# A change to a kernel

A Trainium2 kernel in Tile. Each change is traced through the code before it is run; then its result is given, and at the end why.

## The inputs

From the reference program:

~~~python
kernel_name = 'mk_conv_seq_d4_conv_nchw128_e1eb27'
~~~

The reference program's inputs, by name, type and shape:

~~~text
x: float32 [4, 128, 64, 64]
L0_conv_q_w: float32 [128, 128]
L0_conv_q_b: float32 [128]
L0_conv_v_w: float32 [128, 128]
L0_conv_v_b: float32 [128]
L0_conv_lw1_w: float32 [32, 128]
L0_conv_lw1_b: float32 [32]
L0_conv_lw2_w: float32 [1, 32]
L0_conv_lw2_b: float32 [1]
L0_conv_bw1_w: float32 [32, 128]
L0_conv_bw1_b: float32 [32]
L0_conv_bw2_w: float32 [1, 32]
L0_conv_bw2_b: float32 [1]
L0_conv_lin_w: float32 [128, 128, 3, 3]
L0_conv_lin_b: float32 [128]
L1_conv_W_in: float32 [128, 256]
L1_conv_K_conv: float32 [128, 1, 3, 3]
L1_conv_b_conv: float32 [128]
L1_conv_gamma: float32 [128]
L1_conv_beta: float32 [128]
L1_conv_W_dt: float32 [128, 136]
L1_conv_b_dt: float32 [136]
L1_conv_W_dtr: float32 [8, 128]
L1_conv_b_dtr: float32 [128]
L1_conv_A_log: float32 [128, 64]
L1_conv_D_param: float32 [128]
L1_conv_W_out: float32 [128, 128]
L2_conv_Wf: float32 [1, 128]
L2_conv_bf: float32 [1]
L2_conv_Wg: float32 [1, 128]
L2_conv_bg: float32 [1]
L2_conv_Wh: float32 [128, 128]
L2_conv_bh: float32 [128]
L3_conv_Win: float32 [512, 128]
L3_conv_conv_w: float32 [256, 1, 4]
L3_conv_conv_b: float32 [256]
L3_conv_Wx: float32 [40, 256]
L3_conv_Wdt: float32 [256, 8]
L3_conv_bdt: float32 [256]
L3_conv_A_log: float32 [256, 16]
L3_conv_D: float32 [256]
L3_conv_Wout: float32 [128, 256]
L3_conv_gn_w: float32 [128]
L3_conv_gn_b: float32 [128]
~~~

## The kernel

This version passes the check below. Parts that the changes do not touch are left out, as marked.

~~~python
from contextlib import ExitStack
import concourse.bass as bass
import concourse.tile as tile
from concourse import mybir
# ... lines 5 to 11 stand in the diff
PSUM = bass.MemoryType.PSUM
DRAM = bass.MemoryType.DRAM
P = 128
IMG = 64
L = IMG * IMG
PADW = IMG + 2
NB = 512
# ... lines 19 to 22 left out
class Queue:
    def __init__(self):
        self.run, self.runs = [], []
    def __len__(self):
        return len(self.run) + sum(len(r) for r in self.runs)
    def add(self, *runs):
        self.runs += [list(r) for r in runs]
    def first(self, *runs):
        self.runs[:0] = [list(r) for r in runs]
    def step(self):
        if not self.run:
            self.run = self.runs.pop(0)
        self.run.pop(0)()
    def steps(self, left):
        for _ in range(-(-len(self) // left)):
            self.step()
# ... lines 39 to 46 left out
class Net:
    def __init__(self, ctx, tc, ins, out):
        self.tc, self.nc, self.ins, self.out = tc, tc.nc, ins, out
        self.B = ins["x"].shape[0]
        self.const = ctx.enter_context(tc.tile_pool(name="const", bufs=1))
        dram = ctx.enter_context(tc.tile_pool(name="dram", bufs=1, space=DRAM))
        self.x3 = dram.tile([P, self.B * L], F32, name="x3", tag="x3")
        self.T = 1024
        self.c1 = dram.tile([ins["A_log"].shape[1], L], F32, name="c1", tag="c1")
        self.c3 = dram.tile([ins["A_log3"].shape[2], 2, self.T], F32, name="c3", tag="c3")
        self.x1 = dram.tile([P, L], F32, name="x1", tag="x1")
        self.norms = dram.tile([1, L], F32, name="norms", tag="norms")
        self.y3 = dram.tile([P, self.B * L], F32, name="y3", tag="y3")
        self.shared()
    def pool(self, name, bufs, psum=False):
        if psum:
            return self.tc.tile_pool(name=name, bufs=bufs, space=PSUM)
        return self.tc.tile_pool(name=name, bufs=bufs)
    def load(self, pool, name, src, shape=None):
# ... lines 66 to 81 left out
    def row_sum(self, pool, src, n, tag):
        part = pool.tile([P, n // IMG], F32, name=f"{tag}p", tag=f"{tag}p")
# ... lines 84 to 125 left out
    def shared(self):
        nc, const = self.nc, self.const
        self.ident = const.tile([P, P], F32, name="ident", tag="ident")
        make_identity(nc, self.ident)
# ... lines 130 to 135 left out
    def weights012(self, pool):
# ... lines 137 to 144 left out
        M = self.ins["lw1_wT"].shape[1]
        self.w1_T = pool.tile([P, 2 * M], F32, name="w1_T", tag="w1_T")
        self.w1_b = pool.tile([2 * M, 1], F32, name="w1_b", tag="w1_b")
        self.w2 = pool.tile([2 * M, 2], F32, name="w2", tag="w2")
        nc.vector.memset(self.w2, 0.0)
        for i, n in enumerate(("lw", "bw")):
            r = slice(i * M, (i + 1) * M)
            nc.sync.dma_start(out=self.w1_T[:, r], in_=self.ins[f"{n}1_wT"])
            nc.sync.dma_start(out=self.w1_b[r, :], in_=self.ins[f"{n}1_b"])
            nc.sync.dma_start(out=self.w2[r, i : i + 1], in_=self.ins[f"{n}2_wT"])
# ... lines 155 to 158 left out
        self.quarter = pool.tile([P, 1], F32, name="quarter", tag="quarter")
        nc.vector.memset(self.quarter, 1.0 / 32)
        self.A1 = self.neg_exp(pool, "A1", self.A_log, [P, self.A_log.shape[1]])
# ... lines 162 to 172 stand in the diff
        self.b_cd = pool.tile([NS + R, 1], F32, name="b_cd", tag="b_cd")
        nc.sync.dma_start(out=self.b_cd[0:NS, :], in_=self.ins["b_dt_bc"][NS : 2 * NS, :])
        nc.sync.dma_start(out=self.b_cd[NS:, :], in_=self.ins["b_dt_r"])
        self.W_dtr2 = pool.tile([P, P], F32, name="W_dtr2", tag="W_dtr2")
        nc.sync.dma_start(out=self.W_dtr2[NS : NS + R, :], in_=self.ins["W_dtr"])
        self.diagD1 = self.diagonals(pool, "diagD1", self.D_param, 1)[:, 0, :]
        self.W_inc = pool.tile([P, P], F32, name="W_inc", tag="W_inc")
        mean = pool.tile([P, 1], F32, name="W_mean", tag="W_mean")
# ... lines 181 to 188 stand in the diff
        NT = L // P
        U = NT // 2
        S = NCH * U
        LAG = U + 2
        with self.pool("l0", 1) as big, self.pool("l0t", 2) as tmp, self.pool("l0a", LAG + 3) as ap, \
# ... lines 194 to 198 left out
            def misc(name, rows=P):
                return ps1.tile([rows, NB], F32, name=name, tag="misc")
            def row(name, bufs=2, rows=P):
                return tmp.tile([rows, NB], F32, name=name, tag=name, bufs=bufs)
            def pair():
                return ps2.tile([P, 2, NB], F32, name="lg", tag="lg")
            for c in range(NCH):
                s = bass.ts(c, NB)
                xq = row("xq")
                nc.sync.dma_start(out=xq, in_=self.ins["x"][b, :, s])
# ... lines 209 to 211 left out
                nc.scalar.activation(q, ps[:, 0, :], AF.Identity, bias=self.q_b)
                sq = row("y")
                nc.gpsimd.tensor_tensor(sq, q, q, ALU.mult)
                nc.tensor.matmul(ps[:, 1, :], self.ones, sq, start=True, stop=True)
                own = row("own")
                nc.scalar.activation(own, ps[:, 1, :], AF.Sqrt)
                nc.sync.dma_start(out=self.norms[:, s], in_=own[0:1, :])
                inv = row("z")
                nc.vector.tensor_scalar(inv, own, 1e-4, None, ALU.max)
# ... lines 221 to 223 left out
                ps = misc("v_ps").rearrange("p (a b) -> p a b", b=P)
                for i in range(4):
                    nc.tensor.matmul(ps[:, i, :], xq[:, bass.ts(i, P)], self.v_wT, start=True, stop=True)
                nc.vector.tensor_tensor(
                    vT[:, 4 * c : 4 * c + 4, :], ps,
                    self.v_b.unsqueeze(1).to_broadcast([P, 4, P]), ALU.add,
                )
            kbar = tmp.tile([P, 1], F32, name="kbar", tag="kbar")
# ... lines 232 to 235 left out
            queue = Queue()
# ... lines 237 to 246 left out
                    def go():
                        held["ps"] = misc("th_ps", rows)
                        pe.matmul(held["ps"], lhsT, held[key], start=True, stop=True)
# ... lines 250 to 268 left out
                    dve.tensor_tensor(bound[c], held["own"], ncut[c], ALU.add)
                    dve.scalar_tensor_tensor(bound[c], bound[c], 0.0, held["own"], ALU.max, ALU.mult)
# ... lines 271 to 320 left out
                def a():
                    held["z"] = row("z", 2)
                    act.copy(held["z"], zs.pop(c))
# ... lines 324 to 352 left out
            def convolved(c):
                s = bass.ts(c, NB)
                def taps(kh):
                    def go():
                        if kh == 0:
                            held["cv"] = misc("conv_ps")
                            held["res"] = row("xq")
                            sp.dma_start(out=held["res"], in_=self.ins["x"][b, :, s])
                        self.conv_row(pe, held["cv"], self.lin_wT, ypad, c, kh)
                    return go
# ... lines 363 to 365 left out
                def add():
                    dve.scalar_tensor_tensor(held["y"], held["y"], 0.2, held["y"], ALU.mult, ALU.max)
                    dve.tensor_tensor(held["y"], held["y"], held["res"], ALU.add)
                    sp.dma_start(out=self.x1[:, s], in_=held["y"])
# ... lines 370 to 376 left out
            for i in range(S + LAG + 2):
# ... lines 378 to 388 left out
                if i in due:
                    d = due.pop(i)
                    image(d)
                    if d:
                        queue.add(convolved(d - 1))
                    if d == NCH - 1:
                        queue.add(convolved(d))
# ... lines 396 to 399 left out
                if 0 < i <= S:
# ... lines 401 to 403 left out
                    if i % U == 0:
# ... lines 405 to 407 left out
                        queue.first(held_run)
                if i < S and m == 1 and c + 1 < NCH:
                    queue.add(thresholds(c + 1))
                if queue:
                    queue.steps(max(U - 4 - m, 1) if m < U - 3 else 1)
            queue.steps(1)
    def scan_stream(self, pools, blocks, side):
        pe, dve, act, pool, sp = self.pinned()
        rows, tmp, psd, pst = pools
        G = 2
        items = [(k, n) for k in range(len(blocks)) for n in range(blocks[k].NS)]
        W = self.T
        db, da, p, h, crow, total = {}, {}, {}, {}, {}, {}
        def spread(i):
            if i >= len(items):
# ... lines 423 to 432 stand in the diff
            k, n = items[i]
            B = blocks[k]
            da[i] = tmp.tile([P, W], F32, name="da", tag="da")
            act.activation(da[i], B.delta, AF.Exp, scale=B.decay[:, n : n + 1])
        def load(i):
# ... lines 438 to 440 left out
            t = rows.tile([P, G, W], F32, name="crow", tag="crow")
            from_ = blocks[k].c_rows[n : n + G, :]
            sp.dma_start(out=t, in_=from_.unsqueeze(0).to_broadcast([P, G, W]))
            for g in range(G):
                crow[i + g] = t[:, g, :]
        def summed(i):
            k, n = items[i]
            B = blocks[k]
            if n == 0:
                total[k] = pst.tile([P, W], F32, name="total", tag="total")
                for j in range(W // NB):
                    s = bass.ts(j, NB)
                    pe.matmul(total[k][:, s], B.diag_d, B.u[:, s], start=True, stop=False)
            for j in range(W // NB):
                s = bass.ts(j, NB)
                pe.matmul(total[k][:, s], self.ident, p[i][:, s], start=False, stop=(n == B.NS - 1))
            del p[i]
        def carried(i):
            k, n = items[i]
            B = blocks[k]
            act.copy(B.carry[:, n : n + 1], h[i][:, B.at : B.at + 1])
# ... lines 462 to 467 left out
        for i, (k, n) in enumerate(items):
            B = blocks[k]
            spread(i + 1)
            decayed(i + 2)
            dve.tensor_tensor(db[i], B.du, db[i], ALU.mult)
            if n == 1 and k:
                blocks[k - 1].done(total.pop(k - 1))
            h[i] = tmp.tile([P, W], F32, name="h", tag="h")
            dve.tensor_tensor_scan(
                h[i][:, B.way], da[i][:, B.way], db[i][:, B.way], B.carry[:, n : n + 1], ALU.mult, ALU.add,
            )
            del da[i], db[i]
            p[i] = tmp.tile([P, W], F32, name="p", tag="p")
# ... lines 481 to 487 left out
        summed(len(items) - 1)
        carried(len(items) - 1)
        blocks[-1].done(total.pop(len(blocks) - 1))
# ... lines 491 to 512 stand in the diff
        x = pool.tile([P, L], F32, name=f"x_{b}", tag="x")
        for c in range(NCH):
            s = bass.ts(c, NB)
            self.nc.sync.dma_start(out=x[:, s], in_=self.x1[:, s])
        return x
    def layer1(self, x):
        nc = self.nc
        NS = self.A_log.shape[1]
        W = self.T
        R = self.W_dtr.shape[0]
        pe, dve, act, pool, sp = self.pinned()
# ... lines 524 to 530 stand in the diff
            dve.memset(carry, 0.0)
            diag1 = self.diagonals(big, "diag1", self.K_conv, 9)
            xc = big.tile([P, L], F32, name="xc", tag="xc")
            cpad = self.padded_image(big, "cpad")
            self.exp_tables(act)
# ... lines 536 to 542 stand in the diff
                B.way, B.at = slice(None), W - 1
                B.c_rows = self.c1[:, bass.ts(w, W)]
                held = {}
                def begin():
# ... lines 547 to 553 stand in the diff
                    def a(c):
                        def go():
                            held["ps"] = misc("u0_ps")
                            pe.matmul(held["ps"], self.W_inc, x[:, o(c)], start=True, stop=True)
                        return go
                    def b(c):
# ... lines 560 to 566 stand in the diff
                    def d(half):
                        def go():
                            if half == 0:
                                held["var"] = misc("var_ps")
                            for t in range(half * N // 2, (half + 1) * N // 2):
                                pe.matmul(
                                    held["var"][:, t : t + 1], held["sq"][:, bass.ts(t, P)], self.mean_c[:, 0:1],
                                    start=True, stop=True,
                                )
                        return go
                    def e():
                        held["rs"] = tmp.tile([P, N], F32, name="rs", tag="rs")
                        act.activation(held["rs"], held["var"][:, 0:N], AF.Sqrt, bias=self.eps)
# ... lines 580 to 582 left out
                    def g(c):
                        def go():
                            held["rs", c] = misc("rs_ps")
                            for t in range(NB // P):
                                m = c * NB // P + t
                                pe.matmul(
                                    held["rs", c][:, bass.ts(t, P)], held["rs"][:, m : m + 1].to_broadcast([P, P]),
                                    self.ident, start=True, stop=True,
                                )
                        return go
                    def h():
                        for c in range(C):
                            s = bass.ts(c, NB)
                            dve.tensor_tensor(B.u[:, s], B.u[:, s], held["rs", c], ALU.mult)
                        dve.tensor_scalar(B.u, B.u, self.gamma, self.beta, ALU.mult, ALU.add)
                    steps = []
# ... lines 599 to 646 stand in the diff
                    queue.first(
                        [lambda c=c: finish_a(w * C + c) for c in range(C)] + [lambda c=c: finish_b(w * C + c) for c in range(C)]
                    )
                B.done = done
                return B, runs
            outs = {}
            def finish_a(c):
                outs[c] = misc("o_ps")
# ... lines 655 to 658 left out
            def image(c):
                def a():
                    outs["x"] = misc("xc_ps")
                    pe.matmul(outs["x"], self.W_in[:, P : 2 * P], x[:, bass.ts(c, NB)], start=True, stop=True)
                def b():
                    act.copy(
                        cpad[:, 1 + c * ROWS : 1 + (c + 1) * ROWS, 1 : 1 + IMG],
                        outs["x"].rearrange("p (a b) -> p a b", b=IMG),
                    )
                return [a, b]
            def depthwise(cs):
                steps = []
                def taps(c, kh):
                    def go():
                        if kh == 0:
                            outs["dw", c] = misc("dw_ps")
                        self.conv_row(pe, outs["dw", c], diag1, cpad, c, kh)
                    return go
                for c in cs:
                    steps += [taps(c, kh) for kh in range(3)]
                def silu():
                    for c in cs:
                        act.activation(xc[:, bass.ts(c, NB)], outs["dw", c], AF.Silu, bias=self.b_conv)
                    self.exp_tables(act)
# ... lines 683 to 686 left out
                return steps + [silu, times]
            blocks, runs = [], []
            for w in range(NW):
# ... lines 690 to 698 stand in the diff
                        queue.add(*[image(c) for c in range(NCH)])
# ... lines 700 to 706 stand in the diff
    def layer2(self, b, x):
        nc = self.nc
        NT = L // P
        with self.pool("l2", 1) as big, self.pool("l2t", 2) as tmp, self.pool("l2e", 3) as ep:
# ... lines 711 to 716 left out
            with self.pool("l2p", 4, True) as ps4:
                for c in range(NCH):
                    s = bass.ts(c, NB)
                    ps = ps4.tile([P, NB], F32, name="g_ps", tag="misc")
                    nc.tensor.matmul(ps, self.wg_rep, x[:, s], start=True, stop=True)
                    nc.scalar.activation(g[:, s], ps, AF.Identity, bias=self.bg)
                    nc.vector.tensor_reduce(gx[:, 0, c : c + 1], g[:, s], AX.X, ALU.max)
                    nc.vector.tensor_reduce(gx[:, 1, c : c + 1], g[:, s], AX.X, ALU.min)
                for t in range(NT):
                    ps = ps4.tile([P, NB], F32, name="h_ps", tag="misc")
# ... lines 727 to 734 left out
            with self.pool("l2a", 1, True) as ps1:
                accs = [ps1.tile([P, NB], F32, name=f"acc{c}", tag=f"acc{c}") for c in range(NCH)]
                for t in range(NT):
                    e = ep.tile([P, L], F32, name="e", tag="e")
                    z = tmp.tile([P, 1], F32, name="z", tag="z")
                    nc.scalar.activation(
                        e, g, AF.Exp, bias=ntop[:, t : t + 1], scale=fcol[:, t : t + 1], accum_out=z,
# ... lines 742 to 746 left out
                for c in range(NCH):
                    s = bass.ts(c, NB)
                    o = tmp.tile([P, NB], F32, name="o", tag="o")
                    nc.vector.tensor_tensor(o, accs[c], x[:, s], ALU.add)
                    nc.sync.dma_start(out=self.x3[:, b * L + c * NB : b * L + (c + 1) * NB], in_=o)
    def weights3(self, pool):
        nc = self.nc
        self.load_all(pool, [
            "WinT", "conv_b", "WdtT", "bdt", "A_log3", "D3", "WoutT", "gn_w", "gn_b",
        ])
        self.J = self.A_log3.shape[1]
        self.NS3 = self.A_log3.shape[2]
        self.K3 = self.ins["conv_w"].shape[0]
        J, NS = self.J, self.NS3
        R = self.WdtT.shape[0]
        E = J * P
        self.A3 = self.neg_exp(pool, "A3", self.A_log3, [P, J, NS])
        self.Wk = pool.tile([P, self.K3, E], F32, name="Wk", tag="Wk")
        for i in range(self.K3):
            nc.sync.dma_start(out=self.Wk[:, i, :], in_=self.ins["conv_w"][i : i + 1, :].to_broadcast([P, E]))
# ... lines 767 to 779 stand in the diff
        nc.vector.memset(self.group, 0.0)
        for g in range(P // G):
            nc.vector.memset(self.group[g * G : (g + 1) * G, g * G : (g + 1) * G], 1.0 / (G * L))
    def layer3(self):
        nc = self.nc
        T, N = self.T, self.B * L
# ... lines 786 to 792 stand in the diff
            J, NS, H = self.J, self.NS3, self.K3 - 1
            R = self.WdtT.shape[0]
            E = J * P
            NT = N // T
            recon = big.tile([P, L], F32, name="recon", tag="recon")
            carries = {}
            for forward in (True, False):
# ... lines 800 to 806 stand in the diff
                return scr.tile([P, T], F32, name=name, tag="s")
            class Chunk:
                pass
            def fetch(K):
                lo = K.ch * T
                K.xt = work.tile([P, T + H], F32, name="xt", tag="xt")
                first, end = (lo - H, lo + T) if K.forward else (lo, lo + T + H)
                a, z = max(first, 0), min(end, N)
                if a > first:
                    dve.memset(K.xt[:, 0 : a - first], 0.0)
# ... lines 817 to 822 stand in the diff
                def begin():
                    K.u = work.tile([P, J, T], F32, name="u", tag="u")
# ... lines 825 to 853 stand in the diff
                                act.activation(K.u[:, j, s], held["u", c], AF.Silu, bias=self.conv_b[:, j : j + 1])
                            else:
# ... lines 856 to 926 stand in the diff
                        for c in range(C):
                            act.copy(t[:, bass.ts(c, NB)], held[c])
                        sp.dma_start(out=self.y3[:, lo : lo + T], in_=t)
                    else:
                        at = lo % L
# ... lines 932 to 938 stand in the diff
            def finish(b):
                M = L // T
                held = {}
                def small(name, n=1):
                    return tmp.tile([P, n], F32, name=name, tag=name, bufs=1)
                def sums(m):
                    def go():
                        if m == 0:
                            held["sum"] = small("sum", M)
                        act.activation(scratch("junk"), recon[:, bass.ts(m, T)], AF.Identity, accum_out=held["sum"][:, m : m + 1])
                    return go
                def over_group(key):
                    def go():
                        t = small("one")
                        dve.tensor_reduce(t, held[key], AX.X, ALU.add)
                        held["ps"] = misc("group_ps")
                        pe.matmul(held["ps"][:, 0:1], self.group, t, start=True, stop=True)
# ... lines 956 to 959 left out
                def squares(m):
                    def go():
                        if m == 0:
                            held["dev"] = small("dev", M)
                        act.activation(scratch("junk"), recon[:, bass.ts(m, T)], AF.Square, bias=held["nmean"], accum_out=held["dev"][:, m : m + 1])
                    return go
                def scale():
                    held["scale"] = small("scale")
                    act.activation(held["scale"], held["ps"][:, 0:1], AF.Sqrt, bias=self.eps)
# ... lines 969 to 974 left out
                def silus(m):
                    def go():
                        held["res", m] = scratch("res")
                        sp.dma_start(out=held["res", m], in_=self.x3[:, b * L + m * T : b * L + (m + 1) * T])
                        r = recon[:, bass.ts(m, T)]
                        act.activation(r, r, AF.Silu, bias=held["shift"], scale=held["scale"])
                        if m % 2:
                            self.exp_tables(act)
                    return go
                def outs(m):
                    def go():
                        r = recon[:, bass.ts(m, T)]
                        pool.tensor_tensor(r, r, held["res", m], ALU.add)
                        sp.dma_start(out=self.out[b, :, bass.ts(m, T)], in_=r)
                    return go
                runs = [[sums(m) for m in range(M)] + [over_group("sum"), mean]]
                runs += [[squares(m) for m in range(M)] + [over_group("dev"), scale, shift]]
                for m in range(0, M, 2):
                    def two(f, m=m):
                        def go():
                            f(m)()
                            f(m + 1)()
                        return go
                    runs.append([two(silus), two(outs)])
                return runs
            chunks = []
            for forward in (True, False):
                for ch in range(NT) if forward else reversed(range(NT)):
                    K = Chunk()
                    K.ch, K.forward, K.turn = ch, forward, len(chunks) % 2
                    K.blocks = []
                    for j in range(J):
                        B = Block()
                        B.NS, B.sel, B.decay, B.carry = NS, self.sel3, self.A3[:, j, :], carries[forward][:, j, :]
                        B.diag_d = self.diagD3[:, j, :]
                        B.way, B.at = (slice(None), T - 1) if forward else (slice(None, None, -1), 0)
                        B.c_rows = self.c3[:, K.turn, :]
                        def done(total, K=K, j=j):
                            dve.tensor_tensor(K.sz[:, j, :], K.sz[:, j, :], total, ALU.mult)
                            if j == J - 1:
                                queue.first(*post(K))
                        B.done = done
                        K.blocks.append(B)
# ... lines 1018 to 1029 stand in the diff
def conv_seq_kernel(ctx: ExitStack, tc: tile.TileContext, ins, out: bass.AP):
    net = Net(ctx, tc, ins, out)
    with net.pool("w012", 1) as pool:
# ... lines 1033 to 1040 left out
def layouts(i):
# ... lines 1042 to 1044 left out
    tiles = lambda v: v.reshape(-1, 128, *v.shape[1:]).swapaxes(0, 1)
    B, C = i["x"].shape[:2]
    r = i["L1_conv_W_dtr"].shape[0]
    out = {
        "x": i["x"].reshape(B, C, -1),
# ... lines 1050 to 1061 left out
        "lin_wT": i["L0_conv_lin_w"].transpose(1, 2, 3, 0).reshape(C, 9, C),
        "lin_b": col(i["L0_conv_lin_b"]),
        "W_in": i["L1_conv_W_in"],
        "K_conv": i["L1_conv_K_conv"].reshape(C, 9),
# ... lines 1066 to 1068 left out
        "W_dt": i["L1_conv_W_dt"],
        "b_dt_r": col(i["L1_conv_b_dt"][:r]),
        "b_dt_bc": col(i["L1_conv_b_dt"][r:]),
# ... lines 1072 to 1084 left out
        "WxT": tiles(i["L3_conv_Wx"].T),
        "WdtT": i["L3_conv_Wdt"].T,
        "bdt": tiles(i["L3_conv_bdt"]),
# ... lines 1088 to 1094 left out
def kernel(**inputs):
# ... lines 1096 to 1101 left out
    shape = inputs["x"].shape
# ... lines 1103 to 1113 left out
~~~

## The check

Each version is built for the chip and then run in the instruction-level simulator with its race detector on. The run must end, and the outputs must be finite and agree with the reference within bounds. A version can fail by a data race, a semaphore race, a deadlock, NaN or inf, wrong values, a read of memory that it has not written, or a refusal by the build. The simulator fills memory that was never written with NaN and refuses most reads of bytes that still belong to an earlier tile. Tile gives a tile its slot at its first write; tiles of one tag take their slots in the order in which the code first writes them, while other ready work may be reordered; a deadlock over slots is found when the kernel is built.

## Change 1, to the kernel above

~~~diff
--- before.py
+++ after.py
@@ -5,7 +5,7 @@
 from concourse.masks import make_identity
 from concourse._compat import with_exitstack
 F32 = mybir.dt.float32
-F32R = mybir.dt.float32r
+BF16 = mybir.dt.bfloat16
 AF = mybir.ActivationFunctionType
 ALU = mybir.AluOpType
 AX = mybir.AxisListType
@@ -162,11 +162,15 @@
         self.wg_rep = self.replicated(pool, "wg_rep", self.WgT)
         NS = self.A_log.shape[1]
         R = self.W_dtr.shape[0]
-        self.W_bb = pool.tile([P, 2, NS], F32, name="W_bb", tag="W_bb")
-        self.b_bb = pool.tile([P, 1], F32, name="b_bb", tag="b_bb")
-        for i in range(2):
-            nc.sync.dma_start(out=self.W_bb[:, i, :], in_=self.ins["W_dt"][:, R : R + NS])
-            nc.sync.dma_start(out=self.b_bb[i * NS : (i + 1) * NS, :], in_=self.ins["b_dt_bc"][0:NS, :])
+        self.W_bb = pool.tile([P, 2, P], F32, name="W_bb", tag="W_bb")
+        self.b_bb = pool.tile([P, 2], F32, name="b_bb", tag="b_bb")
+        nc.vector.memset(self.W_bb, 0.0)
+        nc.vector.memset(self.b_bb, 0.0)
+        for g in range(2):
+            n = slice(g * NS // 2, (g + 1) * NS // 2)
+            for at in self.PARTS:
+                nc.sync.dma_start(out=self.W_bb[:, g, at : at + NS // 2], in_=self.ins["W_dt"][:, R + n.start : R + n.stop])
+                nc.sync.dma_start(out=self.b_bb[at : at + NS // 2, g : g + 1], in_=self.ins["b_dt_bc"][n, :])
         self.W_cd = pool.tile([P, NS + R], F32, name="W_cd", tag="W_cd")
         nc.sync.dma_start(out=self.W_cd[:, 0:NS], in_=self.ins["W_dt"][:, R + NS : R + 2 * NS])
         nc.sync.dma_start(out=self.W_cd[:, NS:], in_=self.ins["W_dt"][:, 0:R])
@@ -181,8 +185,24 @@
         nc.vector.tensor_reduce(mean, self.W_in[:, 0:P], AX.X, ALU.add)
         nc.vector.tensor_scalar(mean, mean, 1.0 / P, None, ALU.mult)
         nc.vector.tensor_scalar(self.W_inc, self.W_in[:, 0:P], mean, None, ALU.subtract)
-        self.sel1 = pool.tile([P, NS], F32R, name="sel1", tag="sel1")
-        nc.vector.tensor_tensor(self.sel1, self.ident[:, 0:NS], self.ident[:, NS : 2 * NS], ALU.add)
+        self.sel1 = self.selectors(pool, "sel1", NS // 2)
+    PARTS = (0, 64, 96)
+    def selectors(self, pool, name, n):
+        a, b, c = self.PARTS
+        t = pool.tile([P, n], F32, name=f"{name}f", tag=f"{name}f")
+        self.nc.vector.tensor_tensor(t, self.ident[:, a : a + n], self.ident[:, b : b + n], ALU.add)
+        self.nc.vector.tensor_tensor(t, t, self.ident[:, c : c + n], ALU.add)
+        sel = pool.tile([P, n], BF16, name=name, tag=name)
+        self.nc.vector.tensor_copy(sel, t)
+        return sel
+    def in_parts(self, act, pool, parts, full):
+        return [
+            lambda: act.copy(parts, full),
+            lambda: pool.tensor_tensor(full[64:], full[64:], parts[64:], ALU.subtract),
+            lambda: act.copy(parts[64:], full[64:]),
+            lambda: pool.tensor_tensor(full[96:], full[96:], parts[96:], ALU.subtract),
+            lambda: act.copy(parts[96:], full[96:]),
+        ]
     def layer0(self, b):
         nc = self.nc
         pe, dve, act, pool, sp = self.pinned()
@@ -423,10 +443,14 @@
                 return
             k, n = items[i]
             B = blocks[k]
+            M = B.sel.shape[1]
             db[i] = psd.tile([P, W], F32, name="db", tag="db")
             for j in range(W // NB):
                 s = bass.ts(j, NB)
-                pe.matmul(db[i][:, s], B.sel[:, n : n + 1].to_broadcast([P, P]), B.parts[:, s], start=True, stop=True)
+                pe.matmul(
+                    db[i][:, s], B.sel[:, n % M : n % M + 1].to_broadcast([P, P]), B.parts[:, n // M, s],
+                    start=True, stop=True,
+                )
         def decayed(i):
             if i >= len(items):
                 return
@@ -491,22 +515,18 @@
     def pinned(self):
         nc = self.nc
         return [InOrder(self.tc, e) for e in (nc.tensor, nc.vector, nc.scalar, nc.gpsimd, nc.sync)]
-    def softplus_wide(self, scratch, out, e, W):
+    def softplus_steps(self, out, e, w, d):
         pe, dve, act, pool, sp = self.pinned()
-        w = scratch("sp_w")
-        d = scratch("sp_d")
         def logs():
             act.activation(e, e, AF.Exp, scale=-1.0)
             act.activation(w, e, AF.Ln, bias=1.0)
-        def rests():
-            dve.tensor_scalar(d, e, 1.0, 1.0, ALU.add, ALU.subtract)
-        def add1():
-            pool.tensor_tensor(d, e, d, ALU.subtract)
-        def add2():
-            dve.tensor_tensor(w, w, d, ALU.add)
-        def add3():
-            pool.tensor_tensor(out, out, w, ALU.add)
-        return [logs, rests, add1, add2, add3]
+        return [
+            logs,
+            lambda: dve.tensor_scalar(d, e, 1.0, 1.0, ALU.add, ALU.subtract),
+            lambda: pool.tensor_tensor(d, e, d, ALU.subtract),
+            lambda: pool.tensor_tensor(out, out, w, ALU.add),
+            lambda: pool.tensor_tensor(out, out, d, ALU.add),
+        ]
     def exp_tables(self, act):
         act.preload_act_table_set("natural_log_exp_and_others")
     def fetched(self, pool, b):
@@ -524,7 +544,7 @@
         C = W // NB
         NW = L // W
         with self.pool("l1", 1) as big, self.pool("l1c", 2) as work, self.pool("l1t", 2) as tmp, \
-                self.pool("l1s", 4) as scr, self.pool("l1u", 3) as st, self.pool("l1v", 2) as rows, \
+                self.pool("l1s", 1) as scr, self.pool("l1u", 3) as st, self.pool("l1v", 2) as rows, \
                 self.pool("l1p", 2, True) as ps1, self.pool("l1q", 2, True) as psd, \
                 self.pool("l1z", 1, True) as pst:
             carry = big.tile([P, NS], F32, name="carry", tag="carry")
@@ -536,7 +556,7 @@
             def misc(name, rows=P):
                 return ps1.tile([rows, NB], F32, name=name, tag="misc")
             def scratch(name):
-                return scr.tile([P, W], F32, name=name, tag="s")
+                return scr.tile([P, W], F32, name=name, tag=name)
             def prepared(w):
                 B = Block()
                 B.NS, B.sel, B.decay, B.carry, B.diag_d = NS, self.sel1, self.A1, carry, self.diagD1
@@ -547,7 +567,7 @@
                     B.u = work.tile([P, W], F32, name="u", tag="u")
                     B.delta = work.tile([P, W], F32, name="delta", tag="delta")
                     B.du = work.tile([P, W], F32, name="du", tag="du")
-                    B.parts = work.tile([P, W], F32R, name="parts", tag="parts")
+                    B.parts = work.tile([P, 2, W], BF16, name="parts", tag="parts")
                 def norm():
                     N = W // P
                     o = lambda c: slice(w * W + c * NB, w * W + (c + 1) * NB)
@@ -560,7 +580,7 @@
                         def go():
                             s = bass.ts(c, NB)
                             if c == 0:
-                                held["sq"] = scratch("sq")
+                                held["sq"] = scratch("sq0")
                             act.copy(B.u[:, s], held["ps"])
                             act.activation(held["sq"][:, s], held["ps"], AF.Square)
                         return go
@@ -599,48 +619,44 @@
                     for c in range(C):
                         steps += [a(c), b(c)]
                     return steps + [d(0), d(1), e, f] + [g(c) for c in range(C)] + [h]
-                def rows_of(c):
+                def rows_of(g):
+                    def a():
+                        held["full"] = scratch(f"sq{g}")
+                        for c in range(C):
+                            held["b", c] = misc("b_ps")
+                            pe.matmul(held["b", c], self.W_bb[:, g, :], B.u[:, bass.ts(c, NB)], start=True, stop=True)
+                    def b():
+                        for c in range(C):
+                            act.activation(
+                                held["full"][:, bass.ts(c, NB)], held["b", c], AF.Identity, bias=self.b_bb[:, g : g + 1],
+                            )
+                        aside.add(self.in_parts(act, pool, B.parts[:, g, :], held["full"]))
+                    return [a, b]
+                def steps_of(c):
                     o = slice(w * W + c * NB, w * W + (c + 1) * NB)
                     s = bass.ts(c, NB)
                     def a():
-                        held["b"] = misc("b_ps")
-                        pe.matmul(held["b"], self.W_bb.rearrange("p a b -> p (a b)"), B.u[:, s], start=True, stop=True)
                         held["c"] = misc("c_ps", NS + R)
                         pe.matmul(held["c"], self.W_cd, B.u[:, s], start=True, stop=True)
                     def b():
-                        t = tmp.tile([P, NB], F32, name="b", tag="b")
-                        act.activation(t, held["b"], AF.Identity, bias=self.b_bb)
-                        held["b"] = t
                         t = tmp.tile([NS + R, NB], F32, name="cd", tag="cd")
                         act.activation(t, held["c"], AF.Identity, bias=self.b_cd)
                         held["c"] = t
                         sp.dma_start(out=self.c1[:, o], in_=t[0:NS])
                     def d():
-                        dve.tensor_copy(B.parts[:, s], held["b"])
-                        dve.tensor_tensor(B.parts[NS:, s], held["b"][NS:], B.parts[NS:, s].bitcast(F32), ALU.subtract)
                         held["de"] = misc("de_ps")
                         pe.matmul(held["de"], self.W_dtr2[NS : NS + R, :], held["c"][NS : NS + R], start=True, stop=True)
                     def e():
                         if c == 0:
-                            held["e"] = scratch("sp_e")
+                            held["e"] = scratch("e")
                         act.activation(B.delta[:, s], held["de"], AF.Relu, bias=self.b_dtr)
                         act.activation(held["e"][:, s], held["de"], AF.Abs, bias=self.b_dtr)
+                        if c == C - 1:
+                            aside.add(self.softplus_steps(B.delta, held["e"], B.du, scratch("d")) + [last])
                     return [a, b, d, e]
-                def soft():
-                    return self.softplus_wide(scratch, B.delta, held["e"], W)
                 def last():
                     pool.tensor_tensor(B.du, B.delta, B.u, ALU.mult)
-                runs = [[begin] + norm()]
-                for c in range(C):
-                    runs.append(rows_of(c))
-                lazy = []
-                def part(m):
-                    def go():
-                        if not lazy:
-                            lazy.extend(soft())
-                        lazy[m]()
-                    return go
-                runs.append([part(m) for m in range(5)] + [last])
+                runs = [[begin] + norm()] + [steps_of(c) for c in range(C)] + [rows_of(g) for g in range(2)]
                 def done(total):
                     s = bass.ts(w, W)
                     dve.tensor_tensor(xc[:, s], xc[:, s], total, ALU.add)
@@ -690,9 +706,12 @@
                 B, todo = prepared(w)
                 blocks.append(B)
                 runs.append(todo)
-            queue = Queue()
+            queue, aside = Queue(), Queue()
             queue.add(*runs[0])
-            queue.steps(1)
+            while queue or aside:
+                for q in (queue, aside):
+                    if q:
+                        q.step()
             def side(k, n):
                 if n == 0:
                     if k == 0:
@@ -700,7 +719,9 @@
                     if k + 1 < NW:
                         queue.add(*runs[k + 1])
                     queue.add(depthwise(range(k * C, (k + 1) * C)))
-                queue.steps(max(NS - 8 - n, 1))
+                queue.steps(max(NS - 20 - n, 1))
+                if aside:
+                    aside.steps(max(NS - 5 - n, 1) if n > NS - 18 else len(aside))
             self.scan_stream((rows, st, psd, pst), blocks, side)
             queue.steps(1)
         return x
@@ -767,13 +788,13 @@
             nc.vector.tensor_tensor(self.Wk[:, i, :], self.Wk[:, i, :], self.WinT[:, 0:E], ALU.mult)
         self.Wbcd = pool.tile([P, J, P], F32, name="Wbcd", tag="Wbcd")
         nc.vector.memset(self.Wbcd, 0.0)
-        for i in range(2):
-            nc.sync.dma_start(out=self.Wbcd[:, :, 2 * NS * i : 2 * NS * (i + 1)], in_=self.ins["WxT"][:, :, R : R + 2 * NS])
-        nc.sync.dma_start(out=self.Wbcd[:, :, 64 : 64 + R], in_=self.ins["WxT"][:, :, 0:R])
+        for at in self.PARTS:
+            nc.sync.dma_start(out=self.Wbcd[:, :, at : at + NS], in_=self.ins["WxT"][:, :, R : R + NS])
+        nc.sync.dma_start(out=self.Wbcd[:, :, NS : 2 * NS], in_=self.ins["WxT"][:, :, R + NS : R + 2 * NS])
+        nc.sync.dma_start(out=self.Wbcd[:, :, 32 : 32 + R], in_=self.ins["WxT"][:, :, 0:R])
         self.Wdt2 = pool.tile([P, E], F32, name="Wdt2", tag="Wdt2")
-        nc.sync.dma_start(out=self.Wdt2[64 : 64 + R, :], in_=self.ins["WdtT"])
-        self.sel3 = pool.tile([P, NS], F32R, name="sel3", tag="sel3")
-        nc.vector.tensor_tensor(self.sel3, self.ident[:, 0:NS], self.ident[:, 2 * NS : 3 * NS], ALU.add)
+        nc.sync.dma_start(out=self.Wdt2[32 : 32 + R, :], in_=self.ins["WdtT"])
+        self.sel3 = self.selectors(pool, "sel3", NS)
         self.diagD3 = self.diagonals(pool, "diagD3", self.D3, J)
         G = 32
         self.group = pool.tile([P, P], F32, name="group", tag="group")
@@ -786,7 +807,7 @@
         C = T // NB
         pe, dve, act, pool, sp = self.pinned()
         with self.pool("l3w", 1) as big, self.pool("l3", 2) as work, self.pool("l3t", 2) as tmp, \
-                self.pool("l3x", 4) as scr, self.pool("l3u", 3) as st, self.pool("l3r", 2) as rows, \
+                self.pool("l3x", 2) as scr, self.pool("l3u", 3) as st, self.pool("l3r", 2) as rows, \
                 self.pool("l3p", 2, True) as ps1, self.pool("l3q", 2, True) as psd, \
                 self.pool("l3s", 1, True) as pst:
             self.weights3(big)
@@ -800,7 +821,7 @@
                 carries[forward] = big.tile([P, J, NS], F32, name=f"carry{int(forward)}", tag=f"carry{int(forward)}")
                 nc.vector.memset(carries[forward], 0.0)
             self.exp_tables(act)
-            queue = Queue()
+            queue, aside = Queue(), Queue()
             def misc(name, rows=P):
                 return ps1.tile([rows, NB], F32, name=name, tag="misc")
             def scratch(name):
@@ -817,6 +838,9 @@
                 if z < end:
                     dve.memset(K.xt[:, z - first : T + H], 0.0)
                 sp.dma_start(out=K.xt[:, a - first : z - first], in_=self.x3[:, a:z])
+                if not K.forward:
+                    K.yf = work.tile([P, T], F32, name="yf", tag="yf")
+                    sp.dma_start(out=K.yf, in_=self.y3[:, lo : lo + T])
             def prep(K, after):
                 own = H if K.forward else 0
                 held = {}
@@ -825,29 +849,32 @@
                     K.sz = work.tile([P, J, T], F32, name="sz", tag="sz")
                     K.delta = work.tile([P, J, T], F32, name="delta", tag="delta")
                     K.du = work.tile([P, J, T], F32, name="du", tag="du")
-                    K.parts = work.tile([P, T], F32R, name="parts", tag="parts")
+                    K.parts = work.tile([P, 1, T], BF16, name="parts", tag="parts")
                     for j in range(J):
                         B = K.blocks[j]
                         B.u, B.delta, B.du, B.parts = K.u[:, j, :], K.delta[:, j, :], K.du[:, j, :], K.parts
-                def taps(j, c):
-                    def go():
-                        held["u", c] = misc("u_ps")
-                        for i in range(self.K3):
+                def taps(j, c, half):
+                    def go():
+                        if half == 0:
+                            held["u", c] = misc("u_ps")
+                        for i in range(half * self.K3 // 2, (half + 1) * self.K3 // 2):
                             o = c * NB + (i if K.forward else H - i)
                             pe.matmul(
                                 held["u", c], self.Wk[:, i, bass.ts(j, P)], K.xt[:, o : o + NB],
                                 start=(i == 0), stop=(i == self.K3 - 1),
                             )
                     return go
-                def gate(j):
-                    def go():
-                        for c in range(C):
-                            o = own + c * NB
-                            held["z", c] = misc("z_ps")
-                            pe.matmul(held["z", c], self.WinT[:, E + j * P : E + (j + 1) * P], K.xt[:, o : o + NB], start=True, stop=True)
+                def gate(j, c):
+                    def go():
+                        o = own + c * NB
+                        held["z", c] = misc("z_ps")
+                        pe.matmul(held["z", c], self.WinT[:, E + j * P : E + (j + 1) * P], K.xt[:, o : o + NB], start=True, stop=True)
                     return go
                 def silu(j, key):
                     def go():
+                        if key == "z":
+                            while K.soft[j]:
+                                aside.step()
                         for c in range(C):
                             s = bass.ts(c, NB)
                             if key == "u":
@@ -856,71 +883,65 @@
                                 act.activation(K.sz[:, j, s], held["z", c], AF.Silu)
                         self.exp_tables(act)
                     return go
-                def rows_a():
-                    for c in range(C):
-                        s = bass.ts(c, NB)
+                def rows_a(c):
+                    def go():
                         held["b", c] = misc("bc_ps")
                         for j in range(J):
-                            pe.matmul(held["b", c], self.Wbcd[:, j, :], K.u[:, j, s], start=(j == 0), stop=(j == J - 1))
+                            pe.matmul(held["b", c], self.Wbcd[:, j, :], K.u[:, j, bass.ts(c, NB)], start=(j == 0), stop=(j == J - 1))
+                    return go
                 def rows_b():
+                    K.bc = tmp.tile([P, T], F32, name="bc", tag="bc", bufs=1)
                     for c in range(C):
-                        t = tmp.tile([P, NB], F32, name="bc", tag="bc")
-                        act.copy(t, held["b", c])
-                        held["b", c] = t
-                        sp.dma_start(out=self.c3[:, K.turn, bass.ts(c, NB)], in_=t[NS : 2 * NS])
-                def rows_c():
-                    for c in range(C):
-                        s = bass.ts(c, NB)
-                        t = held["b", c]
-                        dve.tensor_copy(K.parts[:, s], t)
-                        dve.tensor_tensor(K.parts[32:64, s], t[32:64], K.parts[32:64, s].bitcast(F32), ALU.subtract)
+                        act.copy(K.bc[:, bass.ts(c, NB)], held["b", c])
+                    sp.dma_start(out=self.c3[:, K.turn, :], in_=K.bc[NS : 2 * NS])
                 def step_a(j):
                     def go():
                         for c in range(C):
                             held["de", c] = misc("de_ps")
-                            pe.matmul(held["de", c], self.Wdt2[64 : 64 + R, bass.ts(j, P)], held["b", c][64 : 64 + R], start=True, stop=True)
+                            pe.matmul(
+                                held["de", c], self.Wdt2[32 : 32 + R, bass.ts(j, P)], K.bc[32 : 32 + R, bass.ts(c, NB)],
+                                start=True, stop=True,
+                            )
                     return go
                 def step_b(j):
                     def go():
-                        held["e", j] = scratch("sp_e")
+                        e = scratch("e")
                         for c in range(C):
                             s = bass.ts(c, NB)
                             act.activation(K.delta[:, j, s], held["de", c], AF.Relu, bias=self.bdt[:, j : j + 1])
-                            act.activation(held["e", j][:, s], held["de", c], AF.Abs, bias=self.bdt[:, j : j + 1])
-                    return go
-                def soft(j, m):
-                    def go():
-                        if m == 0:
-                            held["sp", j] = self.softplus_wide(scratch, K.delta[:, j, :], held["e", j], T)
-                        held["sp", j][m]()
+                            act.activation(e[:, s], held["de", c], AF.Abs, bias=self.bdt[:, j : j + 1])
+                        aside.add(
+                            self.softplus_steps(K.delta[:, j, :], e, K.du[:, j, :], K.sz[:, j, :]) + [last(j)]
+                        )
+                        if j == J - 1:
+                            aside.add(self.in_parts(act, pool, K.parts[:, 0, :], K.bc))
                     return go
                 def last(j):
                     def go():
                         pool.tensor_tensor(K.du[:, j, :], K.delta[:, j, :], K.u[:, j, :], ALU.mult)
-                    return go
+                        K.soft[j] = False
+                    return go
+                K.soft = [True] * J
                 runs = [[begin]]
                 for j in range(J):
-                    runs.append([taps(j, c) for c in range(C)] + [silu(j, "u")])
-                runs.append([rows_a, rows_b, rows_c])
+                    runs.append([taps(j, c, half) for c in range(C) for half in range(2)] + [silu(j, "u")])
+                runs.append([rows_a(c) for c in range(C)] + [rows_b])
                 for j in range(J):
-                    runs.append([step_a(j), step_b(j)] + [soft(j, m) for m in range(5)] + [last(j)])
-                for j in range(J):
-                    runs.append([gate(j), silu(j, "z")])
+                    runs.append([step_a(j), step_b(j)])
                 if after:
                     runs.append([lambda: fetch(after)])
+                for j in range(J):
+                    runs.append([gate(j, c) for c in range(C)] + [silu(j, "z")])
                 return runs
             def post(K):
                 lo = K.ch * T
                 held = {}
-                def start():
-                    if not K.forward:
-                        K.yf = tmp.tile([P, T], F32, name="yf", tag="yf", bufs=1)
-                        sp.dma_start(out=K.yf, in_=self.y3[:, lo : lo + T])
-                def a():
-                    for c in range(C):
+                def a(c):
+                    def go():
                         held[c] = misc("o_ps")
                         for j in range(J):
                             pe.matmul(held[c], self.WoutT[:, j, :], K.sz[:, j, bass.ts(c, NB)], start=(j == 0), stop=(j == J - 1))
+                    return go
                 def b():
                     if K.forward:
                         t = scratch("yo")
@@ -932,7 +953,7 @@
                         for c in range(C):
                             s = slice(at + c * NB, at + (c + 1) * NB)
                             dve.tensor_tensor(recon[:, s], held[c], K.yf[:, bass.ts(c, NB)], ALU.add)
-                runs = [[start, a, b]]
+                runs = [[a(c) for c in range(C)] + [b]]
                 if not K.forward and lo % L == 0:
                     runs += finish(lo // L)
                 return runs
@@ -1018,12 +1039,17 @@
                     chunks.append(K)
             fetch(chunks[0])
             queue.add(*prep(chunks[0], chunks[1]))
-            queue.steps(1)
+            while queue or aside:
+                for q in (queue, aside):
+                    if q:
+                        q.step()
             def side(k, n):
                 K, j = k // J, k % J
                 if j == 0 and n == 1 and K + 1 < len(chunks):
                     queue.add(*prep(chunks[K + 1], chunks[K + 2] if K + 2 < len(chunks) else None))
                 queue.steps(max((J - j) * NS - 6 - n, 1))
+                if aside:
+                    aside.steps(1 if (J - j) * NS - 5 - n <= 0 else max(len(aside), 1))
             self.scan_stream((rows, st, psd, pst), [B for K in chunks for B in K.blocks], side)
             queue.steps(1)
 @with_exitstack
~~~

### Trace

1. Hunks in order.
- `F32R` gives way to `BF16`.
- `W_bb` becomes [P,2,P], `b_bb` becomes [P,2], both zeroed and then loaded at `PARTS = (0, 64, 96)`.
- `sel1` comes from `selectors`; `in_parts` is new.
- `spread` indexes `n % M`, `n // M` and `parts[:, n // M, s]`.
- `softplus_steps` takes its scratch operands from the caller.
- Layer 1: pool `l1s` goes to 1 buffer with tags per name (`sq0`, `sq1`, `e`, `d`); `parts` becomes [P,2,W] bf16; `rows_of(g)` and `steps_of(c)` replace the old runs; a second queue `aside` is added.
- Layer 3: the `Wbcd`/`Wdt2` layout changes, pool `l3x` drops from 4 to 2, `yf` moves from `post` into `fetch` under pool `l3` (2 buffers), steps are split, `bc` gets one buffer, gates move after `fetch(after)`, and `aside` is added.

2. Selectors and parts. The old `b_bb` layout (`i * NS` for two halves of P rows) gives NS = 64 in layer 1, so each g takes 32 names. The columns written are 0:32, 64:96 and 96:128; columns 32:64 are zero from the memset. `sel1` sums identity columns at 0, 64 and 96, so column n%32 picks exactly those three rows. In layer 3 the old slice 32:64 against `2 * NS` gives NS = 16: B at 0, 64 and 96, C at 16:32, dt at 32:32+R. The rest is zero by `nc.vector.memset(self.Wbcd, 0.0)`. No unwritten row enters the product.

3. Does `in_parts` give three bf16 terms? `parts` = hi; `full[64:]` loses hi and is copied as mid; `full[96:]`, already the residual, loses mid and is copied as lo. The sum is about 24 bits. GpSimd touches only SBUF here (`full`, `parts`), so the PSUM ban does not bite. `B.sel` and `B.parts` are both bf16, and the product goes to fp32 PSUM.

4. Softplus. e = exp(-|x|), w = ln(1+e), d = (e+1)-1 and then e-d, and out gains w and then d. In layer 1 w is `B.du` and d is a scratch; `last` then overwrites `B.du`. In layer 3 w is `K.du[:, j]` and d is `K.sz[:, j]`. Could the gate overwrite `sz` while it serves as d? `while K.soft[j]: aside.step()` runs through `last(j)` before the silu. That closes it.

5. Layer 1 slots with one buffer. `sq0` holds `sq` and then `full` for g=0; the next window's `sq` needs `in_parts` to have been traced. `queue.steps(max(NS - 20 - n, 1))` empties the queue from n=43. `aside.steps(max(NS - 5 - n, 1) ...)` has left = 1 at n=58, which empties it. The next window's runs are added at n=0 of the next block, so `sq0`, `e` and `d` have all their readers earlier in the code. The scan's first read of the new `delta` is by `decayed(i + 2)` at n=62, after n=58. No cycle here.

6. Layer 3 `scratch`, two slots of tag `s`. J is not printed as a number; for J=2, `step_b` makes e0 and e1. The next writer is `yo`, `junk` or the next prep's `e`, in the following chunk. With j=1, `1 if (J - j) * NS - 5 - n <= 0` empties `aside` from n=11, before then. `res` comes in pairs, each consumed by `two(outs)` in the same run. This holds.

7. `rows_a(c)`, `taps(j, c, half)`, `gate(j, c)` and `a(c)` each hold two `misc` banks in one run, and a started run finishes before another begins (`self.run`). `aside` takes no `misc`. The halves of `taps` run 0..K3//2 and on to K3, with start at i=0 and stop at the last. Fine. `Wdt2[32:32+R]` and `K.bc[32:32+R]` start at the same partition 32, a legal row tile.

8. Space in layer 3: `l3x` gives back 8 KiB, `parts` shrinks by 4 KiB over two buffers, `yf` grows by 4 KiB, `bc` is level. The total falls.

9. The moved `yf`: who reads and writes it, and when? Now `fetch` has `K.yf = work.tile(...)` and `sp.dma_start(out=K.yf, in_=self.y3[:, lo : lo + T])`. Chunk 0 is fetched first, `prep(chunks[0], chunks[1])` fetches chunk 1, and while chunk c is scanned, `prep(chunks[K + 1], chunks[K + 2] ...)` fetches c+2. The reader is `b` in `post(c)`. For the last j it is queued by `done`, called at `if n == 1 and k:` of the next block, that is, while c+1 is scanned.

10. Does the pool have enough slots? Let f = NT be the first backward chunk; NT is at least L/T = 4, so f, f+1 and f+2 all exist. yf(f) and yf(f+1) take the two slots. The DMA into yf(f+2) is traced while f is scanned, and must take the slot of yf(f). That slot is free only after `dve.tensor_tensor(recon[:, s], held[c], K.yf[...], ALU.add)` of post(f), which needs the last `total` of chunk f and is traced in f+1.

11. Is that only a delay, or a cycle? With J=2 the queue is emptied by j=1, n=9 of chunk f, so the yf(f+2) DMA comes before the `crow` loads for the rest of f, which `rows` with two buffers of G=2 items cannot have prefetched. Those loads are `sp.dma_start(out=t, ...)` in `scan_stream`, also on `InOrder(self.tc, nc.sync)`. If sync keeps code order, the yf(f+2) DMA waits for post(f), post(f) for `total`, `total` for `p` of the last items, those for `crow`, and `crow` stands behind the waiting DMA. The cycle closes. The body of `InOrder` is left out; its name, and its use on both the scan and the side work, indicate one order per engine, but whether two instances share a chain is not printed.

12. A second fault on the same move: chunk NT has the same `ch` = NT-1 as forward chunk NT-1. Its fetch is traced while NT-2 is scanned, yet `y3` for that range is written by post(NT-1), traced while NT is scanned. The read precedes the write in the code, so dependency tracking makes it a write-after-read. The bytes are unwritten. Chunk NT+1 is fetched in NT-1 after post(NT-2) at the front of the queue, so it is sound.

13. Does `xt` share the slot problem? xt(c+2) takes the slot of xt(c), whose taps and gates were traced during c-1. No.

14. Weighing. Two faults follow from moving `yf`: a slot cycle found when the kernel is built, and a read of unwritten `y3` found only when it runs. The build comes first, so a deadlock is forecast. Were the `crow` loads free to pass the waiting DMA, the unwritten read would be met instead. A pass is not in sight on either path.

Verdict before the run: it deadlocks (chance of passing: 3 in 100).

### Result

The version deadlocked.

~~~text
DeadlockException: Deadlock detected!
Tile yf_39631 (needed by I-39632, InstDMACopy from kernel.py::45) is waiting for a slot of tag 'yf' (without tag= or offset=, a tile's tag is its name) of pool 'l3' (bufs=2); all of that tag's slots are held by yf_38507, yf_39069.
If the tiles on a line above must be live at the same time, raise bufs= for their tag or give some of them another tag.
  line 1136, in kernel: with _tile.TileContext(nc) as tc:
~~~

## Trying a fix

Steps 10 and 11: yf_39631, the third backward load, waits while yf_38507 and yf_39069 hold both slots of 'yf' in 'l3' (bufs=2). Step 12's early read of `y3` hides behind it. The load must follow both the previous reader and that write, so it belongs in `post`.

~~~diff
--- before.py
+++ after.py
@@ -839,7 +839,4 @@
                     dve.memset(K.xt[:, z - first : T + H], 0.0)
                 sp.dma_start(out=K.xt[:, a - first : z - first], in_=self.x3[:, a:z])
-                if not K.forward:
-                    K.yf = work.tile([P, T], F32, name="yf", tag="yf")
-                    sp.dma_start(out=K.yf, in_=self.y3[:, lo : lo + T])
             def prep(K, after):
                 own = H if K.forward else 0
@@ -937,4 +934,8 @@
                 lo = K.ch * T
                 held = {}
+                def start():
+                    if not K.forward:
+                        K.yf = tmp.tile([P, T], F32, name="yf", tag="yf", bufs=1)
+                        sp.dma_start(out=K.yf, in_=self.y3[:, lo : lo + T])
                 def a(c):
                     def go():
@@ -954,5 +955,5 @@
                             s = slice(at + c * NB, at + (c + 1) * NB)
                             dve.tensor_tensor(recon[:, s], held[c], K.yf[:, bass.ts(c, NB)], ALU.add)
-                runs = [[a(c) for c in range(C)] + [b]]
+                runs = [[start] + [a(c) for c in range(C)] + [b]]
                 if not K.forward and lo % L == 0:
                     runs += finish(lo // L)
~~~

Each `yf` load is now traced after the `add` of the preceding post, so one slot suffices, and after post(NT-1) has written `y3`. The tag shrinks from 8 to 4 KiB per partition. One extra queue step shifts pacing slightly, but the queue still empties. The remaining risk is a later fault in the new softplus, bf16 parts or scratch tag, hidden so far; the trace found none, so a pass is likely. Chance of passing: 87 in 100.

The patched version passed the check.

The pass confirms that loading `yf` in `post` removes the slot cycle, with no NaN or race reported; it was not run on a chip. The patch cures the fault, giving up the early `yf` load. One passing run does not show that step 12's read alone would have failed. "must follow both the previous reader" is too strong: with two slots, only the reader two loads back has to come first.

## Why change 1 failed

A tile's slot is free only after its last reader, so when the tiles' last readers come in the order of their loads, as here, and the code first writes more tiles of the tag before that reader than `bufs` holds, counting the tile itself, a later load must wait for it. Moving the load into `fetch`, two chunks ahead of a reader one chunk behind, asks for three. The wait is a deadlock, not only a delay, when that reader in turn needs work that stands behind the waiting load. Before change 1, `start` put the load in the same run as its reader. That place also kept the load behind `post(NT-1)`, which writes the `y3` rows it reads: a DRAM read traced before its write is not made to wait for it.

On a chip. The build stops while the instructions are being ordered, so no program exists and nothing reaches a chip.

The trace in hindsight. Steps 9 to 11 decided it, and the message confirms their three tiles in two slots. Step 11 rests on the left-out body of `InOrder` and on an assumed J=2; the result settles that a cycle exists, not its exact edges.

Step 12's second fault was not run alone, since the build stopped first. The patched version lacks it as well: `post(NT-1)` is put at the queue's front while chunk NT is scanned, and `start` for chunk NT comes only with `post(NT)`, one chunk later.

To carry over. When a tile's load is moved into a prefetch, count against `bufs` the tiles of its tag that the code first writes from its new first write up to its last reader, itself included; where they do not fit, check that the reader needs nothing ordered behind the waiting load. Also check that the DRAM rows it loads are already written at the new place in the code.
